# A change to a kernel

A Trainium2 kernel in Tile for eight cores. Each change is traced through the code before it is run; then its result is given, and at the end why.

## The inputs

From the reference program:

~~~python
kernel_name = 'mk_perceiver_d1_seqx_r4_82156e'
~~~

The reference program's inputs, by name, type and shape, before any split over the cores:

~~~text
x: bfloat16 [64, 32, 256]
ctx_1024: bfloat16 [64, 257, 256]
L0_xattn_Wk: bfloat16 [256, 256]
L0_xattn_Wv: bfloat16 [256, 256]
L0_xattn_bv: bfloat16 [256]
L0_xattn_Wq: bfloat16 [256, 256]
L0_xattn_bq: bfloat16 [256]
L0_xattn_Wo: bfloat16 [256, 256]
L0_xattn_bo: bfloat16 [256]
L0_attn_w_qkv: bfloat16 [256, 3072]
L0_attn_w_gate: bfloat16 [256, 1024]
L0_attn_w_out: bfloat16 [1024, 256]
L0_ffn_gate_w: bfloat16 [8, 256]
L0_ffn_w1: bfloat16 [8, 1024, 256]
L0_ffn_w2: bfloat16 [8, 256, 1024]
L0_ffn_w3: bfloat16 [8, 1024, 256]
~~~

## The kernel

This version passes the check below.

~~~python
import numpy as np
import ml_dtypes
from concourse import bass, mybir
from concourse.libnrt import PhysicalAddress
from concourse.replica_groups import get_dma_mask_from_physical, logical_to_physical_core_id
BF = mybir.dt.bfloat16
F32 = mybir.dt.float32
U32 = mybir.dt.uint32
I32 = mybir.dt.int32
ACT = mybir.ActivationFunctionType
OP = mybir.AluOpType
AX = mybir.AxisListType
GROUPS = [list(range(8))]
ALL = ("core_a", "core_b", "hbm")
EPS = 1e-5
CAP = 128
def input_shard_spec():
    return {
        "x": (ALL, None, None),
        "ctx_1024": (ALL, None, None),
    }
def _constants():
    p = np.arange(128)
    eye = (p[:, None] == p[None, :])
    batch_of = (p[:, None] // 32 == np.arange(4)[None, :])
    causal = (p[:, None] % 32) <= np.arange(32)[None, :]
    before = p[:, None] < p[None, :]
    slots = np.broadcast_to(np.arange(1, 2 * CAP + 1)[None, :], (128, 2 * CAP))
    experts = np.broadcast_to(np.arange(8)[None, :], (128, 8))
    early = np.concatenate([eye, batch_of], axis=1)
    late = np.concatenate([causal, before, np.ones((128, 128)), slots, experts], axis=1)
    return early.astype(ml_dtypes.bfloat16), late.astype(ml_dtypes.bfloat16)
def kernel(tc, ins, outs):
    nc = tc.nc
    pe, dve, act, pool = nc.tensor, nc.vector, nc.scalar, nc.gpsimd
    out = outs[0]
    early_np, late_np = _constants()
    early_d = nc.inline_tensor(early_np, name="early_consts")
    late_d = nc.inline_tensor(late_np, name="late_consts")
    with tc.sbuf_pool(name="sb", bufs=1) as sb, \
            tc.sbuf_pool(name="wk", bufs=2) as wk, \
            tc.psum_pool(name="ps", bufs=7) as ps, \
            tc.psum_pool(name="pf", bufs=1) as pf, \
            tc.manual_schedule(engines={mybir.EngineType.PE, mybir.EngineType.Activation, mybir.EngineType.DVE}):
        def bank(name):
            return ps.tile([128, 512], F32, name=name, tag="mm")
        def tbank(name):
            return bank(name)[:].bitcast(BF)
        early = sb.tile([128, 132], BF, name="early")
        late = sb.tile([128, 32 + 2 * 128 + 2 * CAP + 8], BF, name="late")
        xin = sb.tile([128, 2, 256], BF, name="xin")
        wq = sb.tile([128, 2, 256], BF, name="wq")
        wk_ = sb.tile([128, 2, 256], BF, name="wkx")
        wv = sb.tile([128, 2, 256], BF, name="wv")
        wo = sb.tile([128, 2, 256], BF, name="wo")
        rows = sb.tile([1, 3, 256], BF, name="rows")
        ctx = [sb.tile([128, 4, 2, 256], BF, name=f"ctx{t}") for t in range(2)]
        cl = [sb.tile([4, 256], BF, name=f"cl{t}") for t in range(2)]
        gw = sb.tile([8, 256], BF, name="gw")
        wqkv = [sb.tile([128, 2, 1024], BF, name=f"wqkv{c}") for c in range(3)]
        wgate = sb.tile([128, 2, 1024], BF, name="wgate")
        wout = sb.tile([128, 8, 256], BF, name="wout")
        w1 = sb.tile([128, 8, 256], BF, name="w1")
        w3 = sb.tile([128, 8, 256], BF, name="w3")
        w2 = sb.tile([128, 2, 1024], BF, name="w2")
        def two(ap):
            return ap.rearrange("(a p) d -> p a d", p=128)
        ld = nc.sync.dma_start
        def load_ctx(b, q):
            q(out=ctx[b // 4][:, b % 4:b % 4 + 2].rearrange("p b k d -> p b (k d)"), in_=ins["ctx_1024"][b:b + 2, 0:256, :].rearrange("b (p k) d -> p b (k d)", k=2))
        warm = sb.tile([128, 512], BF, name="warm")
        dve.memset(warm[:], 0.0)
        sc = act.dma_start
        ld(out=xin[:], in_=two(ins["x"][:].rearrange("b t d -> (b t) d")))
        sc(out=early[:], in_=early_d[:])
        ld(out=wq[:], in_=two(ins["L0_xattn_Wq"][:]))
        sc(out=wk_[:], in_=two(ins["L0_xattn_Wk"][:]))
        load_ctx(0, ld)
        load_ctx(2, sc)
        start_exp = sb.tile([128, 1], BF, name="start_exp")
        act.activation(start_exp[:], warm[:, 0:1], ACT.Exp)
        ld(out=rows[:, 0, :], in_=ins["L0_xattn_bq"][:].unsqueeze(0))
        for t in range(2):
            ld(out=cl[t][:], in_=ins["ctx_1024"][4 * t:4 * t + 4, 256, :])
        ld(out=wo[:], in_=two(ins["L0_xattn_Wo"][:]))
        ld(out=wv[:], in_=two(ins["L0_xattn_Wv"][:]))
        for j, nm in ((1, "bv"), (2, "bo")):
            ld(out=rows[:, j, :], in_=ins["L0_xattn_" + nm][:].unsqueeze(0))
        ld(out=gw[:], in_=ins["L0_ffn_gate_w"][:])
        for b in (4, 6):
            load_ctx(b, ld)
        ld(out=wout[:], in_=two(ins["L0_attn_w_out"][:]))
        for c in range(3):
            ld(out=wqkv[c][:], in_=two(ins["L0_attn_w_qkv"][:, 1024 * c:1024 * c + 1024]))
        ld(out=wgate[:], in_=two(ins["L0_attn_w_gate"][:]))
        ld(out=late[:], in_=late_d[:])
        def load_expert(e, dsts):
            for dst, nm in zip(dsts, ("L0_ffn_w1", "L0_ffn_w3", "L0_ffn_w2")):
                ld(out=dst, in_=ins[nm][bass.ds(e, 1)].rearrange("o (a p) d -> p (o a) d", p=128))
        load_expert(nc.sync.partition_id(), (w1[:], w3[:], w2[:]))
        ident = early[:, 0:128]
        batch_of = early[:, 128:132]
        causal4 = late[:, 0:32].unsqueeze(1).to_broadcast([128, 4, 32])
        before = late[:, 32:160]
        ones = late[:, 160:288]
        slots = late[:, 288:288 + 2 * CAP]
        experts = late[:, 288 + 2 * CAP:]
        one_row = sb.tile([1, 128], BF, name="one_row")
        dve.memset(one_row[:], 1.0)
        neg_half = sb.tile([128, 1], F32, name="neg_half")
        dve.memset(neg_half[:], -0.5)
        vv = sb.tile([128, 2, 16, 65], BF, name="vv")
        dve.memset(vv[:, :, :, 64:65], 1.0)
        everys = [sb.tile([128, 8, 256], BF, name=f"every{t}") for t in range(2)]
        identf = sb.tile([128, 128], F32, name="identf")
        filler = pf.tile([128, 512], F32, name="filler")
        def keep_warm(n):
            for i in range(n):
                pe.matmul(filler[:, 0:256], warm[:, 0:128], warm[:, 0:256], start=True, stop=True)
        bks = {}
        steps = {}
        def cpy(e):
            return act.copy if e == "A" else dve.tensor_copy
        def normalize(dst, src, mv, rs):
            dve.tensor_scalar(dst, src, mv[:, 0:1], rs[:], op0=OP.subtract, op1=OP.mult)
        def flip_tok(src, tb):
            for h in range(2):
                pe.transpose(tb[:, h * 128:h * 128 + 128], src[:, h * 128:h * 128 + 128], ident)
        def tok_view(tb):
            return tb[:, 0:256].rearrange("p (h t) -> p h t", h=2)
        def flip_up(src, tb, dh):
            for ht in range(8):
                pe.transpose(tb[:, ht * 128:ht * 128 + 128], src[:, ht, dh * 128:dh * 128 + 128], ident)
        def up_view(tb):
            return tb.rearrange("p (a b) -> p a b", a=8)
        def flip_down(src, tb, dh):
            for ht in range(8):
                pe.transpose(tb[:, ht * 128:ht * 128 + 128], src[:, dh, ht * 128:ht * 128 + 128], ident)
        mvs, rss, sts = {}, {}, {}
        def norm_steps(tag, t, src):
            k = f"{tag}{t}"
            n = 2 if k == "c1" else 1
            w = 256 // n
            sts[k] = sb.tile([128, n, 6], F32, name=f"st_{k}")
            mvs[k] = sb.tile([128, 2], F32, name=f"mv_{k}")
            rss[k] = sb.tile([128, 1], F32, name=f"rs_{k}")
            def moments(e):
                dve.bn_aggr(mvs[k][:], sts[k][:])
                dve.tensor_scalar(rss[k][:], mvs[k][:, 1:2], EPS, None, op0=OP.add)
            steps[f"st_{k}"] = lambda e: dve.bn_stats(sts[k][:, 0], src[:, 0:w])
            if n == 2:
                steps[f"stb{t}"] = lambda e: dve.bn_stats(sts[k][:, 1], src[:, w:256])
            steps[f"mv_{k}"] = moments
            steps[f"rs_{k}"] = lambda e: pool.tensor_tensor(rss[k][:], rss[k][:], neg_half[:], op=OP.pow)
        amat = sb.tile([128, 2, 256], BF, name="amat")
        mmat = sb.tile([128, 2, 256], BF, name="mmat")
        woT = sb.tile([128, 2, 256], BF, name="woT")
        qb = sb.tile([128, 2], F32, name="qb")
        crow = sb.tile([1, 256], BF, name="crow")
        cb = sb.tile([128, 256], BF, name="cb")
        cols = sb.tile([128, 4], BF, name="cols")
        xc = sb.tile([128, 2, 256], F32, name="xc")
        x1 = sb.tile([128, 2, 256], F32, name="x1")
        x2 = sb.tile([128, 2, 256], F32, name="x2")
        xn = [sb.tile([128, 256], BF, name=f"xn{t}") for t in range(2)]
        xb = [sb.tile([128, 256], BF, name=f"xb{t}") for t in range(2)]
        ctxT = [sb.tile([128, 2, 4, 257], BF, name=f"ctxT{t}") for t in range(2)]
        xnT = [sb.tile([128, 2, 128], BF, name=f"xnT{t}") for t in range(2)]
        xbT = [sb.tile([128, 2, 128], BF, name=f"xbT{t}") for t in range(2)]
        qT = [sb.tile([128, 2, 128], BF, name=f"qT{t}") for t in range(2)]
        pr = [sb.tile([128, 257], BF, name=f"pr{t}") for t in range(2)]
        pl = [sb.tile([128, 4], BF, name=f"pl{t}") for t in range(2)]
        sm = [sb.tile([128, 1], F32, name=f"sm{t}") for t in range(2)]
        nm = [sb.tile([128, 1], F32, name=f"nm{t}") for t in range(2)]
        rc = [sb.tile([128, 1], F32, name=f"rc{t}") for t in range(2)]
        pT = [sb.tile([128, 2, 128], BF, name=f"pT{t}") for t in range(2)]
        plT = [sb.tile([4, 128], BF, name=f"plT{t}") for t in range(2)]
        oT = [sb.tile([128, 2, 128], BF, name=f"oT{t}") for t in range(2)]
        def fold_qk(e):
            bks["am"] = bank("amat_ps")
            for dh in range(2):
                for eh in range(2):
                    pe.matmul(bks["am"][:, dh * 256:dh * 256 + 256], wq[:, eh, dh * 128:dh * 128 + 128], wk_[:, eh, :], start=(eh == 0), stop=(eh == 1))
        steps["amat"] = fold_qk
        steps["camat"] = lambda e: cpy(e)(amat[:], bks["am"][:].rearrange("p (a d) -> p a d", a=2))
        def bias_cols(j):
            def run(e):
                bks["col", j] = bank(f"col_ps{j}")
                for eh in range(2):
                    pe.matmul(bks["col", j][:, eh:eh + 1], rows[0:1, j, eh * 128:eh * 128 + 128], one_row[0:1, 0:1], start=True, stop=True)
            steps[f"col{j}"] = run
            steps[f"ccol{j}"] = lambda e: act.copy(cols[:, 2 * j:2 * j + 2], bks["col", j][:, 0:2])
        def fold_bq(e):
            bks["qb"] = bank("qb_ps")
            for dh in range(2):
                for eh in range(2):
                    pe.matmul(bks["qb"][:, dh:dh + 1], wk_[:, eh, dh * 128:dh * 128 + 128], cols[:, eh:eh + 1], start=(eh == 0), stop=(eh == 1))
        steps["qb"] = fold_bq
        steps["cqb"] = lambda e: act.copy(qb[:], bks["qb"][:, 0:2])
        def transpose_wo(e):
            tb = bks["wo"] = tbank("woT")
            for eh in range(2):
                for fh in range(2):
                    pe.transpose(tb[:, eh * 256 + fh * 128:eh * 256 + fh * 128 + 128], wo[:, fh, eh * 128:eh * 128 + 128], ident)
        steps["woT"] = transpose_wo
        steps["cwoT"] = lambda e: cpy(e)(woT[:], bks["wo"][:, 0:512].rearrange("p (a d) -> p a d", a=2))
        def fold_vo(e):
            mm = bks["mm"] = bank("mmat_ps")
            for dh in range(2):
                for eh in range(2):
                    pe.matmul(mm[:, dh * 256:dh * 256 + 256], wv[:, eh, dh * 128:dh * 128 + 128], woT[:, eh, :], start=(eh == 0), stop=(eh == 1))
        steps["mmat"] = fold_vo
        steps["cmmat"] = lambda e: cpy(e)(mmat[:], bks["mm"][:].rearrange("p (a d) -> p a d", a=2))
        def fold_bias(e):
            cr = bks["cr"] = bank("crow_ps")
            for eh in range(2):
                pe.matmul(cr[0:1, 0:256], cols[:, 2 + eh:3 + eh], woT[:, eh, :], start=(eh == 0), stop=False)
            pe.matmul(cr[0:1, 0:256], one_row[0:1, 0:1], rows[0:1, 2, :], start=False, stop=True)
        def bias_rows(e):
            bks["cb"] = bank("cb_ps")
            pe.matmul(bks["cb"][:, 0:256], one_row[0:1, :], crow[:], start=True, stop=True)
        steps["crow"] = fold_bias
        steps["ccrow"] = lambda e: act.copy(crow[:], bks["cr"][0:1, 0:256])
        steps["cb"] = bias_rows
        steps["ccb"] = lambda e: act.copy(cb[:], bks["cb"][:, 0:256])
        def last_keys(e):
            tb = bks["cl"] = tbank("clT")
            for t in range(2):
                for dh in range(2):
                    pe.transpose(tb[:, (t * 2 + dh) * 4:(t * 2 + dh) * 4 + 4], cl[t][:, dh * 128:dh * 128 + 128], ident[0:4, 0:4])
        def copy_last_keys(e):
            for t in range(2):
                act.copy(ctxT[t][:, :, :, 256], bks["cl"][:, t * 8:t * 8 + 8].rearrange("p (h b) -> p h b", h=2))
        steps["clT"] = last_keys
        steps["cclT"] = copy_last_keys
        def attend(t):
            norm_steps("a", t, xin[:, t])
            steps[f"xn{t}"] = lambda e: normalize(xn[t][:], xin[:, t], mvs[f"a{t}"], rss[f"a{t}"])
            def flip_xn(e):
                bks["xn", t] = tbank(f"tb_xn{t}")
                flip_tok(xn[t], bks["xn", t])
            steps[f"txn{t}"] = flip_xn
            steps[f"cxn{t}"] = lambda e: cpy(e)(xnT[t][:], tok_view(bks["xn", t]))
            def context(b):
                def flip(e):
                    tb = bks["ctx", t, b] = tbank(f"ctxT{t}{b}")
                    tv = tb[:, 0:512].rearrange("p (h k) -> p h k", h=2)
                    for kt in range(2):
                        for dh in range(2):
                            pe.transpose(tv[:, dh, kt * 128:kt * 128 + 128], ctx[t][:, b, kt, dh * 128:dh * 128 + 128], ident)
                steps[f"tctx{t}{b}"] = flip
                steps[f"cctx{t}{b}"] = lambda e: cpy(e)(ctxT[t][:, :, b, 0:256], bks["ctx", t, b][:, 0:512].rearrange("p (h k) -> p h k", h=2))
            for b in range(4):
                context(b)
            def queries(e):
                q_ps = bks["q", t] = bank(f"q_ps{t}")
                for oh in range(2):
                    for dh in range(2):
                        pe.matmul(q_ps[:, oh * 128:oh * 128 + 128], amat[:, dh, oh * 128:oh * 128 + 128], xnT[t][:, dh, :], start=(dh == 0), stop=(dh == 1))
            def copy_queries(e):
                for oh in range(2):
                    dve.tensor_scalar(qT[t][:, oh, :], bks["q", t][:, oh * 128:oh * 128 + 128], qb[:, oh:oh + 1], 1.0 / 16.0, op0=OP.add, op1=OP.mult)
            steps[f"q{t}"] = queries
            steps[f"cq{t}"] = copy_queries
            def scores(e):
                sp = bks["s", t] = bank(f"s_ps{t}")
                for b in range(4):
                    for dh in range(2):
                        pe.matmul(sp[32 * b:32 * b + 32, 0:257], qT[t][:, dh, 32 * b:32 * b + 32], ctxT[t][:, dh, b, :], start=(dh == 0), stop=(dh == 1), tile_position=(0, 32 * b))
            steps[f"s{t}"] = scores
            steps[f"nm{t}"] = lambda e: dve.tensor_reduce(nm[t][:], bks["s", t][:, 0:257], axis=AX.X, op=OP.max, negate=True)
            steps[f"ex{t}"] = lambda e: act.activation(pr[t][:], bks["s", t][:, 0:257], ACT.Exp, bias=nm[t][:], scale=1.0, accum_out=sm[t][:])
            def last_probs(e):
                dve.tensor_tensor(pl[t][:], batch_of, pr[t][:, 256:257].to_broadcast([128, 4]), op=OP.mult)
                dve.reciprocal(rc[t][:], sm[t][:])
            def flip_probs(e):
                tb = bks["pT", t] = tbank(f"pT{t}")
                for kt in range(2):
                    pe.transpose(tb[:, kt * 128:kt * 128 + 128], pr[t][:, kt * 128:kt * 128 + 128], ident)
            steps[f"pl{t}"] = last_probs
            steps[f"pT{t}"] = flip_probs
            steps[f"pTl{t}"] = lambda e: pe.transpose(bks["pT", t][0:4, 256:384], pl[t][:], ident)
            steps[f"cpT{t}"] = lambda e: cpy(e)(pT[t][:], tok_view(bks["pT", t]))
            steps[f"cplT{t}"] = lambda e: act.copy(plT[t][:], bks["pT", t][0:4, 256:384])
            def gather(e):
                o_ps = bks["o", t] = bank(f"o_ps{t}")
                for dh in range(2):
                    for b in range(4):
                        for kt in range(2):
                            pe.matmul(o_ps[:, dh * 128 + 32 * b:dh * 128 + 32 * b + 32], ctx[t][:, b, kt, dh * 128:dh * 128 + 128], pT[t][:, kt, 32 * b:32 * b + 32], start=(dh + b + kt == 0), stop=False, skip_group_check=True)
            def gather_last(e):
                for dh in range(2):
                    pe.matmul(bks["o", t][:, dh * 128:dh * 128 + 128], cl[t][:, dh * 128:dh * 128 + 128], plT[t][:], start=False, stop=True, skip_group_check=True)
            steps[f"ol{t}"] = gather_last
            steps[f"o{t}"] = gather
            steps[f"co{t}"] = lambda e: cpy(e)(oT[t][:], bks["o", t][:, 0:256].rearrange("p (h t) -> p h t", h=2))
            def project(e):
                bks["a", t] = bank(f"a_ps{t}")
                for dh in range(2):
                    pe.matmul(bks["a", t][:, 0:256], oT[t][:, dh, :], mmat[:, dh, :], start=(dh == 0), stop=(dh == 1))
            steps[f"a{t}"] = project
            steps[f"xc{t}"] = lambda e: pool.tensor_tensor(xc[:, t], xin[:, t], cb[:], op=OP.add)
            steps[f"x1_{t}"] = lambda e: dve.scalar_tensor_tensor(x1[:, t], bks["a", t][:, 0:256], rc[t][:], xc[:, t], op0=OP.mult, op1=OP.add)
            norm_steps("b", t, x1[:, t])
            steps[f"xb{t}"] = lambda e: normalize(xb[t][:], x1[:, t], mvs[f"b{t}"], rss[f"b{t}"])
            def flip_xb(e):
                bks["xb", t] = tbank(f"tb_xb{t}")
                flip_tok(xb[t], bks["xb", t])
            steps[f"txb{t}"] = flip_xb
            steps[f"cxb{t}"] = lambda e: cpy(e)(xbT[t][:], tok_view(bks["xb", t]))
        for t in range(2):
            bias_cols(t)
            attend(t)
        steps["identf"] = lambda e: dve.tensor_copy(identf[:], ident)
        gg = sb.tile([128, 2, 16, 64], BF, name="gg")
        qk = [sb.tile([128, 8, 2, 128], BF, name=f"qk{t}") for t in range(2)]
        og = [sb.tile([128, 16, 64], BF, name=f"og{t}") for t in range(2)]
        ogT = [sb.tile([128, 8, 128], BF, name=f"ogT{t}") for t in range(2)]
        def feature_steps(t, j2):
            k = f"{t}{j2}"
            ex = sb.tile([128, 512], BF, name=f"ex{k}")
            def project(e):
                f_ps = bks["f", k] = bank(f"f_ps{k}")
                for ji in range(2):
                    j = 2 * j2 + ji
                    for s in range(2):
                        for dh in range(2):
                            pe.matmul(f_ps[:, (2 * ji + s) * 128:(2 * ji + s) * 128 + 128], wqkv[s][:, dh, j * 128:j * 128 + 128], xbT[t][:, dh, :], start=(dh == 0), stop=(dh == 1))
            pos = sb.tile([128, 512], BF, name=f"pos{k}")
            phi = qk[t][:, 2 * j2:2 * j2 + 2].rearrange("p j s t -> p (j s t)")
            def exponent(v):
                if v in "EF":
                    act.activation(ex[:], bks["f", k][:], ACT.Relu, scale=-1.0)
                    act.activation(ex[:], ex[:], ACT.Exp, scale=-1.0)
                else:
                    act.activation(ex[:], bks["f", k][:], ACT.Exp)
            def split(v):
                if v in "DC":
                    (dve if v == "D" else pool).tensor_scalar(ex[:], ex[:], 1.0, None, op0=OP.min)
                else:
                    act.activation(pos[:], bks["f", k][:], ACT.Relu)
            def clamp(v):
                if v == "B":
                    pool.tensor_scalar(ex[:], ex[:], 1.0, None, op0=OP.min)
            def join(v):
                if v in "DC":
                    dve.scalar_tensor_tensor(phi, bks["f", k][:], 1.0, ex[:], op0=OP.add, op1=OP.max)
                elif v == "A":
                    dve.scalar_tensor_tensor(phi, ex[:], 1.0, pos[:], op0=OP.min, op1=OP.add)
                else:
                    (dve if v == "F" else pool).tensor_tensor(phi, ex[:], pos[:], op=OP.add)
            steps["f" + k] = project
            steps["e" + k] = exponent
            steps["cl" + k] = split
            steps["c2" + k] = clamp
            steps["u" + k] = join
        def head_steps(t, c):
            k = f"{t}{c}"
            ogv = og[t][:].rearrange("p (g i q) d -> p g q i d", g=2, q=2)
            ggv = gg[:, t].rearrange("p (g i q) d -> p g q i d", g=2, q=2)
            ogf = og[t][:].rearrange("p h d -> p (h d)")
            def values(e):
                bks["v", k] = bank(f"v_ps{k}")
                for dh in range(2):
                    pe.matmul(bks["v", k][:], xbT[t][:, dh, :], wqkv[2][:, dh, 512 * c:512 * c + 512], start=(dh == 0), stop=(dh == 1))
            def gates(e):
                bks["g", k] = bank(f"g_ps{k}")
                for dh in range(2):
                    pe.matmul(bks["g", k][:], xbT[t][:, dh, :], wgate[:, dh, 512 * c:512 * c + 512], start=(dh == 0), stop=(dh == 1))
            steps["v" + k] = values
            steps["cv" + k] = lambda e: act.copy(vv[:, t, 8 * c:8 * c + 8, 0:64], bks["v", k][:].rearrange("p (h d) -> p h d", h=8))
            steps["g" + k] = gates
            steps["cg" + k] = lambda e: act.activation(gg[:, t, 8 * c:8 * c + 8, :], bks["g", k][:].rearrange("p (h d) -> p h d", h=8), ACT.Tanh, scale=0.5)
            def scores(e):
                ats = bks["at", k] = [bank(f"at_ps{k}{q}") for q in range(2)]
                for i in range(4):
                    j = 4 * c + i
                    for b in range(4):
                        tok = slice(32 * b, 32 * b + 32)
                        for q in range(2):
                            pe.matmul(ats[q][tok, i * 32:i * 32 + 32], qk[t][64 * q:64 * q + 64, j, 1, tok], qk[t][64 * q:64 * q + 64, j, 0, tok], start=True, stop=True, tile_position=(64 * q, 32 * b))
            steps["at" + k] = scores
            am = [sb.tile([128, 4, 32], BF, name=f"am{k}{q}") for q in range(2)]
            def mix(e):
                nvs = bks["n", k] = []
                for q in range(2):
                    nvs.append(bank(f"n_ps{k}{q}")[:, 0:260].rearrange("p (h d) -> p h d", h=4))
                    for i in range(4):
                        for b in range(4):
                            tok = slice(32 * b, 32 * b + 32)
                            pe.matmul(nvs[q][tok, i, :], am[q][tok, i, :], vv[tok, t, 8 * c + 2 * i + q, :], start=True, stop=True, tile_position=(32 * b, 32 * b))
            steps["n" + k] = mix
            def gate_steps(q):
                z = f"{k}{q}"
                dn = sb.tile([128, 4], F32, name=f"dn{z}")
                rd = sb.tile([128, 4], F32, name=f"rd{z}")
                og1 = sb.tile([128, 4, 64], BF, name=f"og1{z}")
                def divide(e):
                    eng = pool if e == "P" else dve
                    eng.tensor_tensor(ogv[:, c, q], og1[:], rd[:].unsqueeze(2).to_broadcast([128, 4, 64]), op=OP.mult)
                steps["am" + z] = lambda e: dve.tensor_tensor(am[q][:], bks["at", k][q][:, 0:128].rearrange("p (h t) -> p h t", h=4), causal4, op=OP.mult)
                steps["dn" + z] = lambda e: dve.tensor_scalar(dn[:], bks["n", k][q][:, :, 64], 2.0, 2e-6, op0=OP.mult, op1=OP.add)
                steps["og" + z] = lambda e: dve.scalar_tensor_tensor(og1[:], ggv[:, c, q], 1.0, bks["n", k][q][:, :, 0:64], op0=OP.add, op1=OP.mult)
                steps["rd" + z] = lambda e: dve.reciprocal(rd[:], dn[:])
                steps["om" + z] = divide
            for q in range(2):
                gate_steps(q)
            def flip(e):
                tb = bks["fl", k] = tbank(f"ogT{k}")
                for kt in range(4):
                    pe.transpose(tb[:, kt * 128:kt * 128 + 128], ogf[:, (4 * c + kt) * 128:(4 * c + kt) * 128 + 128], ident)
            steps["fl" + k] = flip
            steps["cfl" + k] = lambda e: cpy(e)(ogT[t][:, 4 * c:4 * c + 4], bks["fl", k][:, 0:512].rearrange("p (k t) -> p k t", k=4))
            def output(c0, c1):
                if c == 0:
                    bks["y", t] = bank(f"y_ps{t}")
                for kt in range(4 * c, 4 * c + 4):
                    pe.matmul(bks["y", t][:, c0:c1], ogT[t][:, kt, :], wout[:, kt, c0:c1], start=(kt == 0), stop=(kt == 7), skip_group_check=True)
            def route(e):
                for kt in range(4 * c, 4 * c + 4):
                    for part in range(2):
                        pe.matmul(bks["sc", t][:, 0:8], ogT[t][:, kt, :], wog[:, part, kt, :], start=False, stop=(kt == 7 and part == 1))
            steps["y" + k] = lambda e: output(0, 128 if k == "11" else 256)
            if k == "11":
                steps["z11"] = lambda e: output(128, 256)
            steps["sc" + k] = route
        gcT = sb.tile([128, 2, 8], F32, name="gcT")
        gcen = sb.tile([8, 256], F32, name="gcen")
        gsum = sb.tile([8, 1], F32, name="gsum")
        woutT = sb.tile([128, 2, 8, 128], BF, name="woutT")
        gch = sb.tile([128, 2, 16], BF, name="gch")
        wog = sb.tile([128, 2, 8, 8], BF, name="wog")
        wogf = sb.tile([128, 8, 8], F32, name="wogf")
        x1T = [sb.tile([128, 2, 128], F32, name=f"x1T{t}") for t in range(2)]
        m8 = sb.tile([128, 2, 8], F32, name="m8")
        i8 = sb.tile([128, 2, 8], U32, name="i8")
        oh = sb.tile([128, 2, 2, 8], F32, name="oh")
        mask = sb.tile([128, 2, 8], BF, name="mask")
        posm = sb.tile([128, 2, 8], BF, name="posm")
        xh = sb.tile([128, 2, 256], BF, name="xh")
        pick = sb.tile([128, 2, 8, CAP], BF, name="pick")
        nmr = sb.tile([128, 1], F32, name="nmr")
        silu_ready = sb.tile([128, 1], F32, name="silu_ready")
        fullest = sb.tile([128, 1], F32, name="fullest")
        fullest_i = sb.tile([128, 1], I32, name="fullest_i")
        def sum_gate(e):
            dve.tensor_reduce(gsum[:], gw[:], axis=AX.X, op=OP.add)
            dve.tensor_scalar(gsum[:], gsum[:], 1.0 / 256.0, None, op0=OP.mult)
        def flip_gate(e):
            bks["gc"] = bank("gcT_ps")
            for dh in range(2):
                pe.transpose(bks["gc"][:, dh * 8:dh * 8 + 8], gcen[:, dh * 128:dh * 128 + 128], identf[0:8, 0:8])
        def split_gate(e):
            dve.tensor_copy(gch[:, :, 0:8], gcT[:])
            dve.tensor_tensor(gch[:, :, 8:16], gcT[:], gch[:, :, 0:8], op=OP.subtract)
        def fold_router(e):
            bks["wog"] = bank("wog_ps")
            rv = bks["wog"][:, 0:128].rearrange("p (k e) -> p k e", k=8)
            for kt in range(8):
                for dh in range(2):
                    pe.matmul(rv[:, kt, :], woutT[:, dh, kt, :], gch[:, dh, :], start=(dh == 0), stop=(dh == 1))
        def split_router(e):
            rv = bks["wog"][:, 0:128].rearrange("p (k e) -> p k e", k=8)
            dve.tensor_tensor(wogf[:], wogf[:], rv[:, :, 0:8], op=OP.add)
            dve.tensor_copy(wog[:, 0], wogf[:])
            dve.tensor_tensor(wog[:, 1], wogf[:], wog[:, 0], op=OP.subtract)
        steps["gs"] = sum_gate
        steps["gcen"] = lambda e: dve.tensor_scalar(gcen[:], gw[:], gsum[:], None, op0=OP.subtract)
        steps["gcT"] = flip_gate
        steps["cgcT"] = lambda e: act.copy(gcT[:], bks["gc"][:, 0:16].rearrange("p (h e) -> p h e", h=2))
        steps["gch"] = split_gate
        steps["wog"] = fold_router
        steps["cwogf"] = lambda e: act.copy(wogf[:], bks["wog"][:, 0:128].rearrange("p (k e) -> p k e", k=8)[:, :, 8:16])
        steps["cwog"] = split_router
        def wout_steps(dh):
            def flip(e):
                tb = bks["wt", dh] = tbank("woutT")
                for kt in range(8):
                    pe.transpose(tb[:, kt * 128:kt * 128 + 128], wout[:, kt, dh * 128:dh * 128 + 128], ident)
            steps[f"wt{dh}"] = flip
            steps[f"cwt{dh}"] = lambda e: act.copy(woutT[:, dh], up_view(bks["wt", dh]))
        def picks(t, h):
            dve.tensor_tensor(pick[:, t, :, 64 * h:64 * h + 64], slots[:, 64 * h:64 * h + 64].unsqueeze(1).to_broadcast([128, 8, 64]), posm[:, t].unsqueeze(2).to_broadcast([128, 8, 64]), op=OP.is_equal)
        def router_steps(t):
            def flip_x1(e):
                bks["xt", t] = bank(f"xt_ps{t}")
                for h in range(2):
                    pe.transpose(bks["xt", t][:, h * 128:h * 128 + 128], x1[:, t, h * 128:h * 128 + 128], identf[:])
            def base_scores(e):
                bks["sc", t] = bank(f"sc_ps{t}")
                for h in range(2):
                    pe.matmul(bks["sc", t][:, 0:8], x1T[t][:, h, :], gcT[:, h, :], start=(h == 0), stop=False)
            def positions(e):
                bks["pos", t] = bank(f"pos_ps{t}")
                if t == 1:
                    pe.matmul(bks["pos", t][:, 0:8], ones, mask[:, 0], start=True, stop=False)
                pe.matmul(bks["pos", t][:, 0:8], before, mask[:, t], start=(t == 0), stop=True)
            steps[f"xt{t}"] = flip_x1
            steps[f"cxt{t}"] = lambda e: cpy(e)(x1T[t][:], bks["xt", t][:, 0:256].rearrange("p (k t) -> p k t", k=2))
            steps[f"sx{t}"] = base_scores
            steps[f"m8{t}"] = lambda e: dve.max(m8[:, t], bks["sc", t][:, 0:8])
            steps[f"i8{t}"] = lambda e: dve.max_index(i8[:, t], m8[:, t], bks["sc", t][:, 0:8])
            steps[f"oh{t}"] = lambda e: dve.tensor_tensor(oh[:, t], experts.unsqueeze(1).to_broadcast([128, 2, 8]), i8[:, t, 0:2].unsqueeze(2).to_broadcast([128, 2, 8]), op=OP.is_equal)
            steps[f"mk{t}"] = lambda e: dve.tensor_tensor(mask[:, t], oh[:, t, 0], oh[:, t, 1], op=OP.add)
            steps[f"pos{t}"] = positions
            steps[f"posm{t}"] = lambda e: dve.scalar_tensor_tensor(posm[:, t], bks["pos", t][:, 0:8], 1.0, mask[:, t], op0=OP.add, op1=OP.mult)
            def residual(c0, c1):
                dve.tensor_tensor(x2[:, t, c0:c1], x1[:, t, c0:c1], bks["y", t][:, c0:c1], op=OP.add)
            steps[f"x2_{t}"] = lambda e: residual(0, 256 if t == 0 else 128)
            if t == 1:
                steps["x2b1"] = lambda e: residual(128, 256)
            norm_steps("c", t, x2[:, t])
            steps[f"pick{t}"] = lambda e: picks(t, 0)
        steps["nmr"] = lambda e: dve.tensor_scalar(nmr[:], mvs["c0"][:, 0:1], rss["c0"][:], -1.0, op0=OP.mult, op1=OP.mult)
        def rows_first(e):
            if e == "A":
                act.activation(xh[:, 0], x2[:, 0], ACT.Identity, bias=nmr[:], scale=rss["c0"][:])
            else:
                normalize(xh[:, 0], x2[:, 0], mvs["c0"], rss["c0"])
        steps["xh0"] = rows_first
        steps["xh1"] = lambda e: normalize(xh[:, 1], x2[:, 1], mvs["c1"], rss["c1"])
        def count_full(e):
            bks["full"] = bank("full_ps")
            for t in range(2):
                pe.matmul(bks["full"][:, 0:8], ones, mask[:, t], start=(t == 0), stop=(t == 1))
        def find_fullest(e):
            dve.tensor_reduce(fullest[:], bks["full"][:, 0:8], axis=AX.X, op=OP.max)
            dve.tensor_copy(fullest_i[:], fullest[:])
        steps["full"] = count_full
        steps["fulli"] = find_fullest
        steps["silu"] = lambda e: act.activation(silu_ready[:], warm[:, 0:1], ACT.Silu)
        w1T = sb.tile([128, 2, 8, 128], BF, name="w1T")
        w3T = sb.tile([128, 2, 8, 128], BF, name="w3T")
        w2T = sb.tile([128, 8, 256], BF, name="w2T")
        def up_steps(k, dh):
            src, dst = ((w1, w1T), (w3, w3T))[k]
            def flip(e):
                bks["up", k, dh] = tbank("wT")
                flip_up(src, bks["up", k, dh], dh)
            steps[f"up{k}{dh}"] = flip
            steps[f"cup{k}{dh}"] = lambda e: act.copy(dst[:, dh], up_view(bks["up", k, dh]))
        def down_weights(dh):
            tb = tbank("w2T")
            flip_down(w2, tb, dh)
            act.copy(w2T[:, :, dh * 128:dh * 128 + 128], up_view(tb))
        d_banks = {}
        def pack(h):
            for dh in range(2):
                d_banks[h, dh] = bank(f"d_ps{h}{dh}")
                for t in range(2):
                    pe.matmul(d_banks[h, dh][:], xh[:, t, dh * 128:dh * 128 + 128], pick[:, t, :, 64 * h:64 * h + 64], start=(t == 0), stop=(t == 1))
        def pack_first(t):
            for dh in range(2):
                if t == 0:
                    d_banks[0, dh] = bank(f"d_ps0{dh}")
                pe.matmul(d_banks[0, dh][:], xh[:, t, dh * 128:dh * 128 + 128], pick[:, t, :, 0:64], start=(t == 0), stop=(t == 1))
        steps["pack0"] = lambda e: pack_first(0)
        steps["pack"] = lambda e: pack_first(1)
        for t in range(2):
            for j in range(4):
                feature_steps(t, j)
            for c in range(2):
                head_steps(t, c)
                up_steps(t, c)
            wout_steps(t)
            router_steps(t)
        cstats = [(mvs[f"c{t}"], rss[f"c{t}"]) for t in range(2)]
        keep_warm(17)
        order = """
            st_a0 amat st_a1 tctx01 mv_a0 rs_a0 tctx00 col0 identf col1 mv_a1 xn0 camat:D cctx01:A tctx03 txn0 ccol0 ccol1 cctx00:D cctx03:A woT
            cxn0:D qb rs_a1 tctx02 cqb q0 xn1 txn1 clT cwoT:D cctx02:A crow cq0 tctx10 cxn1:D cclT s0 q1 tctx12 nm0 ccrow cctx10:D cb cq1 tctx11 ex0
            tctx13 pT0 mmat pl0 ccb cpT0:D xc0 cctx12:D cctx11:D pTl0 o0 cctx13:A cplT0 ol0 gs cmmat:A s1 gcen co0:A a0 nm1 ex1 x1_0 xc1 wt0 gcT st_b0
            pl1 mv_b0 pT1 wt1 rs_b0 pTl1 cgcT xb0 cpT1:A cplT1 o1 cwt0 ol1 txb0 xt0 co1:D a1 cxb0:D f01 f00 cwt1 cxt0:A e01:D gch x1_1 f02 e00:D st_b1
            v01 mv_b1 cl01:D e02:A g00 u01:D rs_b1 cv01 f03 cl02:A e03:D v00 cl00:D xb1 u00:D cg00 u02:A txb1 cl03:D g01 cv00 cxb1:D cg01 u03:D at00
            am000 f13 at01 am001 am011 e13:D am010 n00 cl13:D f12 e12:F wog dn000 u13:D dn001 og000 n01 og001 f11 dn010 f10 cwogf cl12:F dn011 cwog
            e11:D g10 u12:F rd000 og010 cl11:D og011 v11 u11:D e10:F at11 cl10:F rd001 u10:F g11 am111 rd011 cg10 cv11 om000:P v10 om001:P at10 am110
            rd010 om010:D cg11 am101 n11 dn110 dn111 am100 cv10 xt1 fl00 og110 om011:P rd110 fl01 om110:P rd111 n10 cfl00:A og111 dn100 sx0 sc00 dn101
            cfl01:A sc01 rd100 og100 om111:P om100:P og101 rd101 y00 m80 cxt1:A y01 i80 om101:D oh0 mk0 fl10 x2_0 fl11 cfl10:D silu cfl11:A st_c0 pos0
            sx1 posm0 sc10 sc11 mv_c0 y10 y11 rs_c0 pick0 m81 i81 nmr z11 oh1 x2_1 xh0:A x2b1 st_c1 up11 stb1 up10 mk1 mv_c1 pos1 posm1 rs_c1 up00
            cup11 cup10 pick1 xh1 cup00 full pack0 fulli fill:1 pack up01
        """
        def follow(items):
            for item in items.split():
                name, _, eng = item.partition(":")
                if name == "fill":
                    keep_warm(int(eng))
                else:
                    steps[name](eng)
        follow(order)
        recvs = []
        wt = sb.tile([128, 2, 4], F32, name="wt")
        ohw = sb.tile([128, 2, 2, 8], F32, name="ohw")
        comb = sb.tile([128, 2, 8], F32, name="comb")
        def dispatch(h):
            send = sb.tile([128, 8, 2, 64], BF, name=f"send{h}")
            recv = sb.tile([128, 8, 2, 64], BF, name=f"recv{h}")
            for dh in range(2):
                eng = act.copy if dh == 0 else dve.tensor_copy
                eng(send[:, :, dh, :], d_banks[h, dh][:].rearrange("p (e c) -> p e c", e=8))
            sendf = send[:].rearrange("p e h c -> p e (h c)")
            recvf = recv[:].rearrange("p e h c -> p e (h c)")
            with tc.collective(replica_groups=GROUPS, shared_outs=[recvf], sems=1, stream=f"disp{h}") as cc:
                inc = cc.remote_dma_broadcast_einops(recvf, sendf, remote_sem=cc.sems[0], rearrange="R p S f -> S p R f")
                cc.wait_inc(cc.sems[0], inc, acquire=[recvf])
            recvs.append(recv)
        def gate_weights():
            dve.tensor_tensor(wt[:, :, 0], m8[:, :, 1], m8[:, :, 0], op=OP.subtract)
            for t in range(2):
                dve.tensor_tensor(wt[:, t, 0:1], wt[:, t, 0:1], cstats[t][1][:], op=OP.mult)
            act.activation(wt[:, :, 1], wt[:, :, 0], ACT.Tanh, scale=0.5)
        def combine_weights():
            dve.tensor_scalar(wt[:, :, 2], wt[:, :, 1], -0.5, 0.5, op0=OP.mult, op1=OP.add)
            dve.tensor_scalar(wt[:, :, 3], wt[:, :, 1], 0.5, 0.5, op0=OP.mult, op1=OP.add)
            dve.tensor_tensor(ohw[:], oh[:], wt[:, :, 2:4].unsqueeze(3).to_broadcast([128, 2, 2, 8]), op=OP.mult)
            dve.tensor_tensor(comb[:], ohw[:, :, 0], ohw[:, :, 1], op=OP.add)
        picks(0, 1)
        used = nc.values_load(fullest_i[0:1, 0:1], engines=mybir.ALL_ENGINES, min_val=0, max_val=256)
        late_comb = sb.tile([128, 2, 8], F32, name="late_comb")
        xhT = sb.tile([128, 2, 2, 128], BF, name="xhT")
        late_sl = sb.tile([128, 256], BF, name="late_sl")
        raw1, raw3 = [w[:].rearrange("p a (b d) -> p (a b) d", b=4) for w in wqkv[0:2]]
        raw2 = wqkv[2][:]
        flat1 = wgate[:].rearrange("p a (b d) -> p a b d", b=8)
        flat3, flat2 = [c[:].rearrange("p b k d -> p (b k d)") for c in ctx]
        flat3 = flat3.rearrange("p (a b d) -> p a b d", a=2, b=8)
        flat2 = flat2.rearrange("p (a d) -> p a d", a=8)
        lateT = qk[0][:].rearrange("p j s t -> p j (s t)")
        late_tb = filler[:].bitcast(BF)
        with tc.If(used > CAP):
            gate_weights()
            combine_weights()
            dve.scalar_tensor_tensor(late_comb[:], posm[:], float(CAP) + 0.5, comb[:], op0=OP.is_gt, op1=OP.mult)
            for t in range(2):
                flip_tok(xh[:, t], late_tb)
                dve.tensor_copy(xhT[:, :, t, :], tok_view(late_tb))
            with tc.For_i(0, 8) as e:
                load_expert(e, (raw1, raw3, raw2))
                for dh in range(2):
                    for raw, flat in ((raw1, flat1), (raw3, flat3)):
                        flip_up(raw, late_tb, dh)
                        act.copy(flat[:, dh], up_view(late_tb))
                    flip_down(raw2, late_tb, dh)
                    act.copy(flat2[:, :, dh * 128:dh * 128 + 128], up_view(late_tb))
                for ht in range(8):
                    h1 = filler[:, 0:256]
                    h3 = filler[:, 256:512]
                    for wT, hp in ((flat1, h1), (flat3, h3)):
                        for dh in range(2):
                            pe.matmul(hp, wT[:, dh, ht, :], xhT[:, dh].rearrange("p t c -> p (t c)"), start=(dh == 0), stop=(dh == 1))
                    act.activation(late_sl[:], h1, ACT.Silu)
                    dve.tensor_tensor(lateT[:, ht], late_sl[:], h3, op=OP.mult)
                for t in range(2):
                    yp = filler
                    for ht in range(8):
                        pe.matmul(yp[:, 0:256], lateT[:, ht, t * 128:t * 128 + 128], flat2[:, ht, :], start=(ht == 0), stop=(ht == 7))
                    dve.scalar_tensor_tensor(x2[:, t], yp[:, 0:256], late_comb[:, t, bass.ds(e, 1)], x2[:, t], op0=OP.mult, op1=OP.add)
        picks(1, 1)
        dispatch(0)
        follow("cup01")
        down_weights(0)
        pack(1)
        dispatch(1)
        down_weights(1)
        gate_weights()
        combine_weights()
        pwT = sb.tile([CAP, 8, 2, 128], BF, name="pwT")
        pw = sb.tile([128, 2, 8, CAP], BF, name="pw")
        def weigh(t, g):
            dve.tensor_tensor(pw[:, t, 4 * g:4 * g + 4], pick[:, t, 4 * g:4 * g + 4], comb[:, t, 4 * g:4 * g + 4].unsqueeze(2).to_broadcast([128, 4, CAP]), op=OP.mult)
        def scatter_weights(t):
            tb = tbank(f"pwT{t}")
            for e in range(8):
                pe.transpose(tb[:, e * 128:e * 128 + 128], pw[:, t, e], ident)
            tv = tb.rearrange("p (e t) -> p e t", e=8)
            act.copy(pwT[:, 0:4, t, :], tv[:, 0:4])
            dve.tensor_copy(pwT[:, 4:8, t, :], tv[:, 4:8])
        hT = sb.tile([128, 8, 8, CAP], BF, name="hT")
        for half in range(2):
            for ht in range(8):
                h1 = bank(f"h1{half}{ht}")
                h3 = bank(f"h3{half}{ht}")
                for wT, hp in ((w1T, h1), (w3T, h3)):
                    for dh in range(2):
                        pe.matmul(hp[:], wT[:, dh, ht, :], recvs[half][:, :, dh, :], start=(dh == 0), stop=(dh == 1))
                sl = wk.tile([128, 512], BF, name=f"sl{half}{ht}", tag="sl", bufs=3)
                act.activation(sl[:], h1[:], ACT.Silu)
                dve.tensor_tensor(hT[:, ht, :, 64 * half:64 * half + 64], sl[:].rearrange("p (r c) -> p r c", r=8), h3[:].rearrange("p (r c) -> p r c", r=8), op=OP.mult)
                if half == 0 and ht in (2, 3, 4, 5):
                    weigh((ht - 2) // 2, ht % 2)
        yrecvs = []
        res = sb.tile([128, 2, 256], BF, name="res")
        def return_rows(dh, groups):
            ysend = sb.tile([CAP, 8, 128], BF, name=f"ysend{dh}")
            yrecv = sb.tile([CAP, 8, 128], BF, name=f"yrecv{dh}")
            yrecvs.append(yrecv)
            for i, (r0, r1) in enumerate(groups):
                yp = bank(f"yp{dh}{r0}")
                for r in range(r0, r1):
                    for ht in range(8):
                        pe.matmul(yp[:, (r - r0) * 128:(r - r0) * 128 + 128], hT[:, ht, r, :], w2T[:, ht, dh * 128:dh * 128 + 128], start=(ht == 0), stop=(ht == 7))
                eng = dve.tensor_copy if i == len(groups) - 1 else act.copy
                eng(ysend[:, r0:r1], yp[:, 0:(r1 - r0) * 128].rearrange("p (r d) -> p r d", d=128))
            with tc.collective(replica_groups=GROUPS, shared_outs=[yrecv[:]], sems=1, stream=f"back{dh}") as cc:
                inc = cc.remote_dma_broadcast_einops(yrecv[:], ysend[:], remote_sem=cc.sems[0], rearrange="R p S f -> S p R f")
                cc.wait_inc(cc.sems[0], inc, acquire=[yrecv[:]])
        scatter_weights(0)
        return_rows(0, ((0, 4), (4, 8)))
        return_rows(1, ((0, 4), (4, 6), (6, 8)))
        def add_rows(t, dh):
            r_ps = bank(f"r_ps{t}{dh}")
            cols = slice(dh * 128, dh * 128 + 128)
            for e in range(8):
                pe.matmul(r_ps[:, 0:128], pwT[:, e, t, :], yrecvs[dh][:, e, :], start=(e == 0), stop=(e == 7))
            dve.tensor_tensor(res[:, t, cols], x2[:, t, cols], r_ps[:, 0:128], op=OP.add)
        scatter_weights(1)
        for dh in range(2):
            for t in range(2):
                add_rows(t, dh)
        ov = out[:].rearrange("b q d -> (b q) d").rearrange("(r t p) d -> p r t d", r=8, t=2)
        with tc.collective(replica_groups=GROUPS, shared_outs=[every[:] for every in everys], sems=3, stream="rows") as cc:
            for arm in tc.SwitchCoreId([mybir.EngineType.Pool, mybir.EngineType.SP], n=512):
                rank = arm.logical % 8
                root = arm.logical - rank
                arrivals = 0
                for r in range(1, 8):
                    src = logical_to_physical_core_id(root + r, arm.node_id_4)
                    dst = logical_to_physical_core_id(root, arm.node_id_4)
                    engines = get_dma_mask_from_physical(src, dst)
                    arrivals += bin(engines).count("1")
                    if r == rank:
                        pa = PhysicalAddress.from_phys(dst)
                        for dh in range(2):
                            cols = slice(dh * 128, dh * 128 + 128)
                            for t in range(2):
                                cc.remote_dma(everys[t][:, rank, cols], res[:, t, cols], remote_sem=cc.sems[dh * (t + 1)], pid=pa.pnc, routing_id=pa.rid, dma_engine_mask=engines)
                if rank == 0:
                    nc.sync.dma_start(out=ov[:, 0], in_=res[:])
                    cc.wait_entry_barrier(synchronizes=[every[:] for every in everys])
                    cc.wait_inc(cc.sems[0], 2 * arrivals, acquire=[every[:] for every in everys])
                    for t in range(2):
                        cc.wait_inc(cc.sems[1 + t], arrivals, acquire=[everys[t][:]])
                        nc.sync.dma_start(out=ov[:, 1:8, t], in_=everys[t][:, 1:8])
~~~

## The check

Each version is built for the chip and then run in the instruction-level simulator with its race detector on. The run must end, and the outputs must be finite and agree with the reference within bounds. A version can fail by a data race, a semaphore race, a deadlock, NaN or inf, wrong values, a read of memory that it has not written, or a refusal by the build. The simulator fills memory that was never written with NaN and refuses most reads of bytes that still belong to an earlier tile. Tile gives a tile its slot at its first write; tiles of one tag take their slots in the order in which the code first writes them, while other ready work may be reordered; a deadlock over slots is found when the kernel is built.

## Change 1, to the kernel above

~~~diff
--- before.py
+++ after.py
@@ -84,11 +84,11 @@
             ld(out=cl[t][:], in_=ins["ctx_1024"][4 * t:4 * t + 4, 256, :])
         ld(out=wo[:], in_=two(ins["L0_xattn_Wo"][:]))
         ld(out=wv[:], in_=two(ins["L0_xattn_Wv"][:]))
+        for b in (4, 6):
+            load_ctx(b, ld)
         for j, nm in ((1, "bv"), (2, "bo")):
             ld(out=rows[:, j, :], in_=ins["L0_xattn_" + nm][:].unsqueeze(0))
         ld(out=gw[:], in_=ins["L0_ffn_gate_w"][:])
-        for b in (4, 6):
-            load_ctx(b, ld)
         ld(out=wout[:], in_=two(ins["L0_attn_w_out"][:]))
         for c in range(3):
             ld(out=wqkv[c][:], in_=two(ins["L0_attn_w_qkv"][:, 1024 * c:1024 * c + 1024]))
@@ -567,17 +567,17 @@
         cstats = [(mvs[f"c{t}"], rss[f"c{t}"]) for t in range(2)]
         keep_warm(17)
         order = """
-            st_a0 amat st_a1 tctx01 mv_a0 rs_a0 tctx00 col0 identf col1 mv_a1 xn0 camat:D cctx01:A tctx03 txn0 ccol0 ccol1 cctx00:D cctx03:A woT
-            cxn0:D qb rs_a1 tctx02 cqb q0 xn1 txn1 clT cwoT:D cctx02:A crow cq0 tctx10 cxn1:D cclT s0 q1 tctx12 nm0 ccrow cctx10:D cb cq1 tctx11 ex0
-            tctx13 pT0 mmat pl0 ccb cpT0:D xc0 cctx12:D cctx11:D pTl0 o0 cctx13:A cplT0 ol0 gs cmmat:A s1 gcen co0:A a0 nm1 ex1 x1_0 xc1 wt0 gcT st_b0
-            pl1 mv_b0 pT1 wt1 rs_b0 pTl1 cgcT xb0 cpT1:A cplT1 o1 cwt0 ol1 txb0 xt0 co1:D a1 cxb0:D f01 f00 cwt1 cxt0:A e01:D gch x1_1 f02 e00:D st_b1
-            v01 mv_b1 cl01:D e02:A g00 u01:D rs_b1 cv01 f03 cl02:A e03:D v00 cl00:D xb1 u00:D cg00 u02:A txb1 cl03:D g01 cv00 cxb1:D cg01 u03:D at00
-            am000 f13 at01 am001 am011 e13:D am010 n00 cl13:D f12 e12:F wog dn000 u13:D dn001 og000 n01 og001 f11 dn010 f10 cwogf cl12:F dn011 cwog
-            e11:D g10 u12:F rd000 og010 cl11:D og011 v11 u11:D e10:F at11 cl10:F rd001 u10:F g11 am111 rd011 cg10 cv11 om000:P v10 om001:P at10 am110
-            rd010 om010:D cg11 am101 n11 dn110 dn111 am100 cv10 xt1 fl00 og110 om011:P rd110 fl01 om110:P rd111 n10 cfl00:A og111 dn100 sx0 sc00 dn101
-            cfl01:A sc01 rd100 og100 om111:P om100:P og101 rd101 y00 m80 cxt1:A y01 i80 om101:D oh0 mk0 fl10 x2_0 fl11 cfl10:D silu cfl11:A st_c0 pos0
-            sx1 posm0 sc10 sc11 mv_c0 y10 y11 rs_c0 pick0 m81 i81 nmr z11 oh1 x2_1 xh0:A x2b1 st_c1 up11 stb1 up10 mk1 mv_c1 pos1 posm1 rs_c1 up00
-            cup11 cup10 pick1 xh1 cup00 full pack0 fulli fill:1 pack up01
+            st_a0 st_a1 mv_a0 tctx01 mv_a1 cctx01:A amat camat:A rs_a0 rs_a1 col0 xn0 xn1 ccol0 txn0 tctx02 cxn0:D txn1 cctx02:A clT tctx00 qb cqb
+            cxn1:D q0 identf cctx00:D cclT tctx03 q1 cctx03:A cq0 woT tctx11 cq1 tctx10 s0 col1 cwoT:A nm0 cctx10:D ccol1 tctx13 cctx11:A tctx12
+            cctx12:D cctx13:D ex0 pl0 crow mmat ccrow pT0 s1 cb ccb xc0 pTl0 cpT0:D nm1 cplT0 o0 cmmat:D ol0 gs xc1 ex1 pl1 co0:A pT1 cpT1:A a0 gcen
+            x1_0 st_b0 pTl1 cplT1 o1 gcT ol1 co1:A wt1 mv_b0 cgcT rs_b0 gch cwt1 a1 wt0 xb0 x1_1 txb0 xt0 xt1 cwt0 cxb0:D cxt1:A f01 st_b1 e01:D mv_b1
+            f00 f02 cxt0:D e00:D v00 f03 cl01:D rs_b1 e02:D xb1 cv00 v01 e03:A g01 u01:D g00 cl02:D cl03:A cv01 cl00:D u02:D u00:D at00 u03:A txb1
+            am001 am000 cg01 at01 wog cg00 n00 cxb1:A am010 am011 dn001 dn000 n01 cwogf og001 rd001 om001:P f11 e11:B cwog c211:B f10 e10:D f12 cl11:B
+            dn011 rd000 dn010 og000 f13 og010 u11:B g10 e12:D cl10:D e13:A og011 v10 cl13:A u10:D v11 at10 cl12:D cg10 rd010 rd011 u12:D u13:A om000:P
+            am100 cv10 am101 g11 om010:D om011:P at11 cv11 cg11 fl00 am111 am110 cfl00:A n10 dn101 dn100 rd101 fl01 n11 og101 om101:P sx0 cfl01:A
+            dn111 dn110 og100 sc00 rd100 rd111 og110 silu sc01 rd110 og111 y00 y01 m80 om111:D om100:P i80 oh0 om110:P fl10 cfl10:A x2_0 fl11 cfl11:A
+            sx1 mk0 pos0 st_c0 mv_c0 posm0 sc10 y10 sc11 pick0 y11 rs_c0 z11 m81 up11 nmr i81 x2_1 oh1 xh0:A x2b1 st_c1 stb1 up10 mk1 mv_c1 pos1 full
+            up01 cup11 pack0 rs_c1 cup10 posm1 cup01 pick1 xh1 fulli fill:1 pack
         """
         def follow(items):
             for item in items.split():
@@ -656,7 +656,7 @@
                     dve.scalar_tensor_tensor(x2[:, t], yp[:, 0:256], late_comb[:, t, bass.ds(e, 1)], x2[:, t], op0=OP.mult, op1=OP.add)
         picks(1, 1)
         dispatch(0)
-        follow("cup01")
+        follow("up00 cup00")
         down_weights(0)
         pack(1)
         dispatch(1)
~~~

### Trace

1. Hunks in order.
 - Hunk 1 moves `load_ctx(4, ld)` and `load_ctx(6, ld)`, which write `ctx[1]`, ahead of the `bv`/`bo` rows and `gw`.
 - Hunk 2 replaces the `order` string. This resets the PE, ACT and DVE order, some copy engines, the variants of the feature steps (03:A, 11:B, 12:D, 13:A, 10:D) and the sequence in which tag "mm" (7 banks) is first written. `up01 cup01` now lie inside the string and `up00 cup00` leave it.
 - Hunk 3 turns `follow("cup01")` into `follow("up00 cup00")` after `dispatch(0)`.

2. Hunk 1. `load_ctx(4)` writes `ctx[1][:, 0:2]` and `load_ctx(6)` writes `ctx[1][:, 2:4]`. The first readers are the `tctx1x` transposes and `o1`, all traced after the loads. No other writer touches `ctx[1]` before `load_expert` in the `If`, which reaches it only through the view `flat2`. The shapes are the same, so only the queue position moves.

3. Is any step missing or doubled? Counting families: `f`, `e`, `cl` and `u` have 8 each; `am`, `dn`, `rd`, `og` and `om` 8 each; `at`, `n`, `v`, `cv`, `g`, `cg`, `fl` and `cfl` 4 each. `sc` has 4; `y00 y01 y10 y11 z11` are there. `up11 up10 up01` with their copies sit in the string, and `up00 cup00` in hunk 3, so `w1T` and `w3T` are complete before the `for half` loop reads them. Nothing is lost.

4. Read before write in the first attention, as the string is traced. `q0` reads `amat` (`camat:A` earlier) and `xnT[0]` (`cxn0:D` earlier). `cq0` reads `qb` (`ccol0`, `qb`, `cqb` earlier). `s0` reads four context blocks: `cctx01`, `cctx02`, `cctx00`, `cctx03`, plus column 256 from `cclT`; all five precede it. `s1` follows `cctx10`, `cctx11`, `cctx12`, `cctx13` and `cq1`. `crow` follows `ccol1` and `cwoT`; `xc0` follows `ccb`; `a0` follows `cmmat:D` and `co0:A`. Each read has its writer in front.

5. `pT1 cpT1:A a0 ... pTl1 cplT1`: ACT reads columns 0:256 of the bank before PE writes `bks["pT", t][0:4, 256:384]`. Could PE write while ACT reads the bank? Both accesses are to one tile, and Tile serializes a same-bank pair of two engines. `cplT1` then reads the written columns, and `o1`/`ol1` follow both copies.

6. Linear attention. `at00` needs j 0..3, so `u00` and `u01`: both earlier. `at01` needs `u02` and `u03:A`: `u03:A` stands just after `at00` and before `at01`. `at10` needs `u11:B` and `u10:D`, and both come first. `at11` follows `u12:D u13:A`. `n00` follows `am001 am000` and `cv00`; `n10` follows `am100 am101 cv10`; `n11` follows `am111 am110 cv11`. `fl00` follows `om001`, `om000`; `fl11` follows `om111`, `om110`.

7. New variants. Is B legal? `e11:B` is not in "EF", so ACT writes `ex` with Exp. `c211:B` resolves to key "c2"+"11", and `clamp` runs `pool.tensor_scalar(ex[:], ex[:], 1.0, ...)` on SBUF. `cl11:B` lets ACT read the PSUM bank and write `pos`. `u11:B` selects `pool.tensor_tensor(phi, ex[:], pos[:], op=OP.add)`, again SBUF only; GpSimd cannot reach PSUM, as the Trainium skill's PSUM page states, and it does not here. Order `e11, c211, cl11, u11` gives min(exp,1)+relu. Variant A gives the same through `op0=OP.min, op1=OP.add`, with `e03, cl03, u03` and `e13, cl13, u13` in order. D gives max(x+1, min(exp,1)). All equal elu+1, up to bf16 rounding.

8. Space. Written `pos` tiles go from `pos10, pos12` to `pos03, pos11, pos13`, 1 KiB more if only written tiles count. Even with all sixteen `ex`/`pos` tiles the total is about 206,500 bytes plus small tiles and padding. The SBUF page's usable figure is about 208 KiB, 212,992 bytes. If all tiles count, the total equals that of the passing kernel; if only written ones do, five unwritten `pos` tiles leave over 5 KiB more.

9. PSUM slots, live "mm" banks in traced order. Start: `txn0 tctx02` 2; `clT tctx00 qb` up to 4. Around `s0 col1`: {wo, c11, c10, s0, col1} = 5. After `ex0` none remain. `s1 cb`: {mm, pT0, s1, cb} = 4. `xt1`: {wt0, xb0, xt0, xt1} = 4. Middle: `f03` makes 5, `cv00` frees one, `v01 g01` make 6, `u01` frees `f01`, `g00` makes 6 again. `cl03:A`, `cv01`, `u02`, `u00` leave 2, `at00` 4, `txb1` 5.

10. Continuing: `at01 wog` give {xb1, two at, wog} = 4 after `cg00`, and `n00` makes 6. After `am010 am011` 3 remain; `n01` makes 5. `f11 f10 f12` peak at 6 and `cl11:B` frees one. `at10` makes {f12, g10, v10, v11, two at} = 6. `n11` makes 5. End: {up11, up10, pos1, full, up01} = 5, `cup11` frees one, `pack0` adds two for 6. The eighth bank is never wanted, so a cycle over slots has no place to form.

11. Router and tail. `gcT` follows `gcen` and `identf`; `wog` follows `cwt1`, `cwt0`, `gch`; `sc00` follows `cwog`, `sx0`, `cfl00`; `m80` comes after `sc01`. `sx1` follows `cxt1:A`, which follows `x1_1`, `xt1`. `st_c1` reads columns 0:128 after `x2_1`, and `stb1` reads 128:256 after `x2b1`. `nmr` follows `rs_c0` and precedes `xh0:A`. `pack0` has `xh0` and `pick0`; `pack` has `xh1` and `pick1`. `fulli` precedes `values_load`. `pos1` and `full` follow `mk1`.

12. Hunk 3. `up00` reads `w1` after the `If`; inside it, `load_expert(e, (raw1, raw3, raw2))` overwrites `wqkv` only, so `w1` is intact. Across the `If` just `d_banks[0, 0]` and `d_banks[0, 1]` stay live, and the branch uses `filler`. After the copies in `dispatch(0)`, `up00`, `down_weights(0)` and `pack(1)` have room.

13. Weighing. All reads follow their writers, live banks peak at 6 of 7, and no semaphore line is edited. The riskiest new access is the Pool chain `c211:B`/`u11:B` on `ex` and `pos`, closed by its order after `e11` and `cl11` and its SBUF-only operands. Rounding shifts in the features could in principle alter a near tie of the router, a slight risk. The forecast is a pass.

Verdict before the run: it passes the check (chance of passing: 93 in 100).

### Result

The version passed the check.

## Why change 1 passed

A near version read memory that it had not written, or went out of bounds:

~~~text
concourse.bass_interp.WorkerFailure: Worker process crashed during simulation: 1 (exit code 1), 2 (exit code 1), 3 (exit code 1), 4 (exit code 1), 5 (exit code 1), 6 (exit code 1), 7 (exit code 1), 8 (exit code 1)
Worker 1 raised RuntimeError: Attempt to read data for sbuf tensor fullest_i_246 (id: 111) accessed memory that's uninitialized
(The other workers' errors are in this exception's `raised`, and on stderr.)
~~~

From that version to this one:

~~~diff
--- before.py
+++ after.py
@@ -568,15 +568,15 @@
         keep_warm(17)
         order = """
-            tctx00 amat cctx00:A st_a0 mv_a0 st_a1 rs_a0 col0 mv_a1 xn0 identf ccol0 txn0 tctx03 tctx01 cxn0:A qb rs_a1 tctx02 camat:D cctx03:A q0 xn1
-            cqb clT cctx02:A txn1 cctx01:D woT cq0 cclT tctx11 tctx10 cwoT:D s0 cxn1:A col1 tctx12 tctx13 cctx11:D q1 cctx10:A ccol1 nm0 ex0 crow pT0
-            cctx12:D gs ccrow mmat pl0 cpT0:D gcen cctx13:A cq1 cmmat:D pTl0 cplT0 cb o0 ol0 ccb xc0 s1 nm1 co0:A gcT a0 x1_0 ex1 wt1 st_b0 pT1 xc1
-            pl1 wt0 mv_b0 cgcT pTl1 cpT1:A rs_b0 gch o1 cplT1 xb0 ol1 cwt1 cwt0 xt0 cxt0:A co1:D txb0 a1 cxb0:D f00 f01 x1_1 e00:D f02 f03 e01:D st_b1
-            mv_b1 e02:D cl00:D u00:D g01 v00 cl01:D e03:F cl02:D cl03:F u01:D rs_b1 at00 u02:D v01 xb1 cv00 u03:F am001 am000 g00 txb1 cxb1:D cg01
-            at01 am010 n00 am011 cv01 cg00 dn000 dn001 f11 e11:D n01 f12 og000 wog e12:E og001 rd000 cwogf rd001 cl11:D cl12:E f10 dn011 e10:D dn010
-            u11:D og010 g10 v10 og011 f13 g11 rd010 cwog om001:P om000:P cv10 u12:E v11 e13:D cg10 om010:P rd011 cl10:D u10:D cg11 at10 cl13:D cv11
-            om011:P u13:D fl00 fl01 am100 am101 at11 cfl00:A am110 n10 sx0 cfl01:A am111 dn100 dn101 n11 og101 xt1 rd101 og100 dn110 sc00 sc01 y00
-            rd100 og110 om101:P cxt1:A rd110 y01 om100:P m80 silu dn111 i80 og111 oh0 rd111 mk0 fl10 cfl10:A om110:P x2_0 pos0 st_c0 om111:P posm0
-            mv_c0 sx1 fl11 sc10 cfl11:D y10 sc11 y11 z11 rs_c0 pick0 m81 nmr i81 x2_1 xh0:A oh1 x2b1 st_c1 up11 up01 cup11 stb1 mk1 mv_c1 pos1 posm1
-            pack0 up00 full cup01 cup00 pick1 rs_c1 xh1 fill:1 pack
+            st_a0 st_a1 mv_a0 tctx01 mv_a1 cctx01:A amat camat:A rs_a0 rs_a1 col0 xn0 xn1 ccol0 txn0 tctx02 cxn0:D txn1 cctx02:A clT tctx00 qb cqb
+            cxn1:D q0 identf cctx00:D cclT tctx03 q1 cctx03:A cq0 woT tctx11 cq1 tctx10 s0 col1 cwoT:A nm0 cctx10:D ccol1 tctx13 cctx11:A tctx12
+            cctx12:D cctx13:D ex0 pl0 crow mmat ccrow pT0 s1 cb ccb xc0 pTl0 cpT0:D nm1 cplT0 o0 cmmat:D ol0 gs xc1 ex1 pl1 co0:A pT1 cpT1:A a0 gcen
+            x1_0 st_b0 pTl1 cplT1 o1 gcT ol1 co1:A wt1 mv_b0 cgcT rs_b0 gch cwt1 a1 wt0 xb0 x1_1 txb0 xt0 xt1 cwt0 cxb0:D cxt1:A f01 st_b1 e01:D mv_b1
+            f00 f02 cxt0:D e00:D v00 f03 cl01:D rs_b1 e02:D xb1 cv00 v01 e03:A g01 u01:D g00 cl02:D cl03:A cv01 cl00:D u02:D u00:D at00 u03:A txb1
+            am001 am000 cg01 at01 wog cg00 n00 cxb1:A am010 am011 dn001 dn000 n01 cwogf og001 rd001 om001:P f11 e11:B cwog c211:B f10 e10:D f12 cl11:B
+            dn011 rd000 dn010 og000 f13 og010 u11:B g10 e12:D cl10:D e13:A og011 v10 cl13:A u10:D v11 at10 cl12:D cg10 rd010 rd011 u12:D u13:A om000:P
+            am100 cv10 am101 g11 om010:D om011:P at11 cv11 cg11 fl00 am111 am110 cfl00:A n10 dn101 dn100 rd101 fl01 n11 og101 om101:P sx0 cfl01:A
+            dn111 dn110 og100 sc00 rd100 rd111 og110 silu sc01 rd110 og111 y00 y01 m80 om111:D om100:P i80 oh0 om110:P fl10 cfl10:A x2_0 fl11 cfl11:A
+            sx1 mk0 pos0 st_c0 mv_c0 posm0 sc10 y10 sc11 pick0 y11 rs_c0 z11 m81 up11 nmr i81 x2_1 oh1 xh0:A x2b1 st_c1 stb1 up10 mk1 mv_c1 pos1 full
+            up01 cup11 pack0 rs_c1 cup10 posm1 cup01 pick1 xh1 fulli fill:1 pack
         """
         def follow(items):
@@ -657,5 +657,5 @@
         picks(1, 1)
         dispatch(0)
-        follow("up10 fulli cup10")
+        follow("up00 cup00")
         down_weights(0)
         pack(1)
~~~

The near version broke at the hand-off of the expert count. `nc.values_load(fullest_i[0:1, 0:1], ...)` is traced after `follow(order)` and feeds `tc.If(used > CAP)`. Only `find_fullest`, the step `fulli`, writes `fullest_i`.

In this version the string ends `mk1 mv_c1 pos1 full up01 cup11 ... fulli fill:1 pack`. The mask is therefore complete, `full` counts it, and `fulli` converts the maximum before the load.

The near version's string had `full` but no `fulli`. That step stood in `follow("up10 fulli cup10")`, after `dispatch(0)` and so after the load and the `If`. The load came first in the trace, so the later write could not become its producer.

The message names the tensor, `fullest_i_246`, and calls it uninitialized on worker 1, as the lines predict; all eight workers crashed, but the errors of the other seven are not printed. The rule comes from the code and the message: a step writes when `follow` reaches its name, and a read traced earlier gets no data from it.

Here the later call is `follow("up00 cup00")`. It completes `w1T` before the `for half` loop and leaves nothing for `values_load` to miss. What the near version would do on a chip is not run.

The trace in hindsight. Step 11 decided it: "`fulli` precedes `values_load`" is the line the near version broke, though the trace gave it only a short sentence and named the Pool chain as the riskiest access.

Step 2 is false in "`load_expert` in the `If`, which reaches it only through the view `flat2`". `load_expert` there writes `raw1`, `raw3`, `raw2`, all views of `wqkv`; `ctx[1]` is written by `act.copy(flat2[...])`. Step 12 states the `wqkv` part correctly. The conclusion about the moved loads stands.

Step 8 is false in "Written `pos` tiles go from `pos10, pos12`" and in "1 KiB more". The kernel before the change also has `cl02:A`, which writes `pos02`, so three `pos` tiles are written before and three after. The five unwritten tiles of 1 KiB each make exactly 5 KiB, not over 5 KiB. Step 1's list of changed variants likewise leaves out 02, which goes from A to D. The conclusion that the tiles fit stands.

The bank counts of steps 9 and 10 recount as stated, with a peak of 6 of 7. The pass settles, for the check's inputs, the space doubt of step 8 and the router near-tie of step 13.

To carry over. When a change rewrites a list that sets the order of named steps, find for each value loaded into a register the step that writes it, and check that its name comes before the load, not in a later call.
